# A change to a kernel

A Trainium2 kernel in Tile. Each change is traced through the code before it is run; then its result is given, and at the end why.

## The inputs

From the reference program:

~~~python
kernel_name = 'mk_flamingo_gated_d2_seqx_r4_0fbf85'
~~~

The reference program's inputs, by name, type and shape:

~~~text
x: float32 [4, 512, 256]
ctx_1024: float32 [4, 512, 256]
g_xattn: float32 [2]
g_ffn: float32 [2]
L0_xattn_Wq: float32 [256, 256]
L0_xattn_bq: float32 [256]
L0_xattn_Wk: float32 [256, 256]
L0_xattn_bk: float32 [256]
L0_xattn_Wv: float32 [256, 256]
L0_xattn_bv: float32 [256]
L0_xattn_Wo: float32 [256, 256]
L0_xattn_bo: float32 [256]
L0_ffn_W1: float32 [1024, 256]
L0_ffn_b1: float32 [1024]
L0_ffn_W2: float32 [256, 1024]
L0_ffn_b2: float32 [256]
L1_xattn_Wq: float32 [256, 256]
L1_xattn_Wk: float32 [256, 256]
L1_xattn_Wv: float32 [256, 256]
L1_ffn_W_router: float32 [256, 4]
L1_ffn_W1: float32 [4, 256, 1024]
L1_ffn_b1: float32 [4, 1024]
L1_ffn_Wo: float32 [1024, 256]
L1_ffn_bo: float32 [256]
L1_ffn_ln_gamma: float32 [256]
L1_ffn_ln_beta: float32 [256]
~~~

## The kernel

This version passes the check below. Parts that the changes do not touch are left out, as marked.

~~~python
from contextlib import ExitStack
import numpy as np
import concourse.bass as bass
import concourse.tile as tile
from concourse import mybir
from concourse.bass import ts
from concourse.masks import make_identity
from concourse._compat import with_exitstack
F32 = mybir.dt.float32
U32 = mybir.dt.uint32
AF = mybir.ActivationFunctionType
ALU = mybir.AluOpType
AX = mybir.AxisListType
PSUM = bass.MemoryType.PSUM
ET = mybir.EngineType
P = 128
B, S, D = 4, 512, 256
H, DK = 16, 16
NT = S // P
NC = D // P
HG = 4
HP = 32
VW = DK + 1
FF, NF = 1024, 8
NE = 4
SCALE = 1.0 / np.sqrt(DK)
DECAY = 0.1
TT = B * NT
T_FULL = 9
T_ALL = TT + NE - 1
LEAD = 6
SLOT = 3.1
SPARE = (DK, 0)
@with_exitstack
def flamingo_kernel(ctx: ExitStack, tc: tile.TileContext, t: dict, out: bass.AP):
# ... lines 36 to 39 left out
    const = ctx.enter_context(tc.tile_pool(name="const", bufs=1))
    wts = ctx.enter_context(tc.tile_pool(name="wts", bufs=2))
    dram = ctx.enter_context(tc.tile_pool(name="dram", bufs=1, space=bass.MemoryType.DRAM))
    sml = ctx.enter_context(tc.tile_pool(name="sml", bufs=4))
    ps = ctx.enter_context(tc.tile_pool(name="ps", bufs=8, space=PSUM))
    def bank_psum(name):
        return ps.tile([P, 512], F32, tag="bank", name=name)
    x = [const.tile([P, NT, D], F32, tag=f"x{b}", name=f"x{b}") for b in range(B)]
    cT = [const.tile([P, NC, S], F32, tag=f"cT{b}", name=f"cT{b}") for b in range(B)]
    def load_x(b):
        nc.sync.dma_start(out=x[b], in_=t["x"][b].rearrange("(n p) d -> p n d", p=P))
    def load_c(b, eng):
        eng.dma_start(out=cT[b], in_=t["ctxT"][b].rearrange("(c p) s -> p c s", p=P))
    def load_attn(layer):
        got = {}
        for src in ("wk", "wv", "wq"):
            w = const.tile([P, NC, D], F32, tag=src, name=f"{src}{layer}")
            nc.sync.dma_start(out=w, in_=t[f"{src}{layer}"].rearrange("(c p) f -> p c f", p=P))
            got[src] = w
        return got
    cols = const.tile([P, 3 * NC + 2 + 4 * NT], F32, tag="cols", name="cols")
# ... lines 61 to 68 left out
    gates = const.tile([P, 4], F32, tag="gates", name="gates")
# ... lines 70 to 72 left out
    rows = const.tile([P, 5, D], F32, tag="rows", name="rows")
    nc.sync.dma_start(out=rows, in_=t["rows"].partition_broadcast(P))
    bo0, b20, bo1, gam1, bet1 = (rows[:, i, :] for i in range(5))
    wo0 = const.tile([P, NC, D], F32, tag="wo0", name="wo0")
    nc.sync.dma_start(out=wo0, in_=t["wo0"].rearrange("(c p) f -> p c f", p=P))
    b10 = const.tile([P, NF], F32, tag="b10", name="b10")
    nc.sync.dma_start(out=b10, in_=t["b10"])
    def weight_place(name):
        return wts.tile([P, NC * FF + NF], F32, tag="wff", name=name)
# ... lines 82 to 89 left out
    wr = const.tile([P, NC, HP], F32, tag="wr", name="wr")
    nc.sync.dma_start(out=wr, in_=t["wr"].rearrange("(c p) e -> p c e", p=P))
    ident = const.tile([P, P], F32, tag="ident", name="ident")
    make_identity(nc, ident)
    power = const.tile([P, NT], F32, tag="power", name="power")
    nc.gpsimd.memset(power, -0.5)
    warm = const.tile([P, 1], F32, tag="warm", name="warm")
    nc.scalar.activation(warm, power[:, 0:1], AF.Exp)
    att = tc.tile_pool(name="att", bufs=2)
    act = att.__enter__()
    kpos = act.tile([P, S], F32, tag="q2", name="kpos")
# ... lines 101 to 103 left out
    bqk = const.tile([P, 2, NC, 2], F32, tag="bqk", name="bqk")
    kext = {}
    def query_key_biases():
        for i in range(2):
            for e in range(2):
                nc.vector.tensor_scalar_mul(bqk[:, i, :, e], qkb[:, i, :], half[:, e : e + 1])
    def key_rows(tt, e, eng):
        kx = wts.tile([P, S], F32, tag="xg", name=f"kx{tt}{e}", bufs=4)
        beta = sml.tile([P, NT], F32, tag="beta", name=f"beta{tt}{e}")
        eng.tensor_scalar(beta, ext[:, e, 1, :], bqk[:, 1, tt, e : e + 1], None, ALU.add)
        for kt in range(NT):
            eng.tensor_scalar(
                kx[:, ts(kt, P)], kpos[:, ts(kt, P)], ext[:, e, 0, kt : kt + 1],
                beta[:, kt : kt + 1], ALU.mult, ALU.add,
            )
        kext[tt, e] = kx
    tok = sml.tile([P, NT], F32, tag="tokpos", name="tokpos", bufs=1)
# ... lines 121 to 123 left out
    m_sb = [[], []]
    def maxima_places(layer):
        for e in range(2):
            m = act.tile([P, NT, HG, HP], F32, tag=f"m{layer}{e}", name=f"m{layer}{e}", bufs=1)
            nc.gpsimd.memset(m, 0.0)
            if layer == 0:
                for n in range(NT):
                    r = SPARE[e] + 1 + n
                    nc.gpsimd.memset(m[:, n, :, r : r + 1], -1.0)
                    nc.gpsimd.tensor_copy(
                        m[:, n, :, r + NT : r + NT + 1],
                        tok[:, n : n + 1].unsqueeze(1).to_broadcast([P, HG, 1]),
                    )
            m_sb[layer].append(m)
    def counting(shape, pattern, base, up, name):
        c = const.tile([P, *shape], F32, tag=name, name=name)
        nc.gpsimd.iota(
            c, pattern=pattern, base=base, channel_multiplier=up,
            allow_small_or_imprecise_dtypes=True,
        )
        return c
    dec = const.tile([P, P], F32, tag="dec", name="dec")
    tg = const.tile([P, 4], F32, tag="tg", name="tg")
    gx0, gx1, gf0, gf1 = (tg[:, i : i + 1] for i in range(4))
# ... lines 148 to 150 left out
    def decay():
        nc.scalar.activation(tg, gates, AF.Tanh)
        nc.scalar.activation(dec, dec, AF.Abs)
        nc.scalar.activation(dec, dec, AF.Exp, scale=-DECAY)
    VC = H * VW + HP - VW
    v_sb = []
    def value_places(i):
        v = act.tile([P, NT, VC + 1], F32, tag=f"v{i}", name=f"v{i}", bufs=1)
        nc.gpsimd.memset(v, 0.0)
        vh = v[:, :, 0 : H * VW].rearrange("p n (h w) -> p n h w", w=VW)
        for n in range(NT):
            nc.gpsimd.memset(vh[:, n, :, DK : DK + 1], 1.0)
        v_sb.append((v, vh))
    kone = const.tile([P, 2], F32, tag="kone", name="kone")
    ones = const.tile([P, P], F32, tag="ones", name="ones")
    before = const.tile([P, P], F32, tag="before", name="before")
    order = const.tile([P, NT, NE], F32, tag="order", name="order")
    made = {}
    count = const.tile([P, TT + 1, NE], F32, tag="count", name="count")
    def other_constants():
        nc.gpsimd.memset(kone, 1.0)
        nc.gpsimd.tensor_tensor(kone, kone, half, ALU.subtract)
        nc.gpsimd.memset(ones, 1.0)
        nc.gpsimd.memset(before, 1.0)
        nc.gpsimd.affine_select(
            before, before, pattern=[[1, P]], base=-1, channel_multiplier=-1,
            compare_op=ALU.is_ge, fill=0.0,
        )
        for e in range(NE):
            nc.gpsimd.memset(order[:, :, e : e + 1], float(NE - e))
        made["from_one"] = counting([P], [[1, P]], 1, 0, "from_one")
        made["tiles_of"] = counting([TT], [[P, TT]], 0, 0, "tiles_of")
        made["token"] = counting([TT], [[P, TT]], 1, 1, "token")
        made["part"] = counting([1], [[0, 1]], 0, 1, "part")
        made["below"] = const.tile([P, NE + 1, NE], F32, tag="below", name="below")
        nc.gpsimd.memset(made["below"], 0.0)
        for e in range(1, NE + 1):
            nc.gpsimd.memset(made["below"][:, e, 0:e], float(P))
        nc.gpsimd.memset(count[:, 0, :], 0.0)
        for row, g in ((b20, gf0), (gam1, gf1), (bet1, gf1)):
            nc.gpsimd.tensor_scalar(row, row, g, None, ALU.mult)
    def output_bias():
        bvm = wts.tile([P, 512], F32, tag="h", name="bvm", bufs=8)[:, 0 : NC * P]
        bvm = bvm.rearrange("p (c m) -> p c m", c=NC)
        nc.gpsimd.tensor_copy(bvm, bvc.unsqueeze(2).to_broadcast([P, NC, P]))
        pb = bank_psum("pbv")[:, 0:D]
        for c in range(NC):
            nc.tensor.matmul(
                pb, lhsT=bvm[:, c, :], rhs=wo0[:, c, :], start=(c == 0), stop=(c == NC - 1)
            )
        nc.vector.tensor_tensor(bo0, bo0, pb, ALU.add)
        nc.gpsimd.tensor_scalar(bo0, bo0, gx0, None, ALU.mult)
    def quantize(flat, name):
        thr = sml.tile([P, 2], F32, tag="qthr", name=f"qthr_{name}")
        part = sml.tile([P, 4], F32, tag="qpart", name=f"qpart_{name}")
        def totals():
            for i in range(4):
                dump = wts.tile([P, 512], F32, tag="h", name=f"abs_{name}{i}", bufs=8)
                nc.scalar.activation(dump, flat[:, ts(i, 512)], AF.Abs, accum_out=part[:, i : i + 1])
        def total():
            nc.vector.tensor_reduce(part[:, 0:1], part, AX.X, ALU.add)
        def limits():
            tot = bank_psum(f"qtot_{name}")
            nc.tensor.matmul(tot[:, 0:1], lhsT=ones, rhs=part[:, 0:1], start=True, stop=True)
            mean = sml.tile([P, 1], F32, tag="qmean", name=f"qmean_{name}")
            nc.vector.tensor_scalar(mean, tot[:, 0:1], 1.0 / (D * FF), 1e-5, ALU.mult, ALU.add)
            nc.vector.tensor_scalar(thr[:, 0:1], mean, 0.5, None, ALU.mult)
            nc.vector.tensor_scalar(thr[:, 1:2], mean, -0.5, None, ALU.mult)
        negs = {}
        def under(i):
            def run():
                negs[i] = wts.tile([P, 512], F32, tag="h", name=f"neg_{name}{i}", bufs=8)
                nc.gpsimd.tensor_scalar(negs[i], flat[:, ts(i, 512)], thr[:, 1:2], None, ALU.is_lt)
            return run
        def over(i):
            def run():
                w = flat[:, ts(i, 512)]
                nc.vector.scalar_tensor_tensor(w, w, thr[:, 0:1], negs[i], ALU.is_gt, ALU.subtract)
            return run
# ... lines 230 to 234 left out
    def layernorm(src, dst, eps, name, eng=None, sums=False, meanwhile=None):
        mv = sml.tile([P, NT, 2], F32, tag="mv", name=f"mv_{name}")
        var, rstd, fix, off = (
            sml.tile([P, NT], F32, tag=v, name=f"{v}_{name}") for v in ("var", "rstd", "fix", "off")
        )
        def half_stats(n0):
            for n in range(n0, n0 + NT // 2):
                st = sml.tile([P, 6], F32, tag="st", name=f"st_{name}{n}")
                nc.vector.bn_stats(st, src[:, n, :])
                nc.vector.bn_aggr(mv[:, n, :], st)
        def sum_stats():
            tot = sml.tile([P, 2, NT], F32, tag="tot", name=f"tot_{name}", bufs=1)
            dump = wts.tile([P, D], F32, tag="h", name=f"dump_{name}", bufs=8)
            for n in range(NT):
                nc.scalar.activation(dump, src[:, n, :], AF.Identity, accum_out=tot[:, 0, n : n + 1])
            nc.gpsimd.tensor_scalar(off, tot[:, 0, :], -1.0 / D, None, ALU.mult)
            for n in range(NT):
                nc.scalar.activation(
                    dump, src[:, n, :], AF.Square, bias=off[:, n : n + 1],
                    accum_out=tot[:, 1, n : n + 1],
                )
            nc.gpsimd.tensor_scalar(var, tot[:, 1, :], 1.0 / D, eps, ALU.mult, ALU.add)
        def deviations():
            if not sums:
                (nc.vector if meanwhile else nc.gpsimd).tensor_scalar(
                    var, mv[:, :, 1], eps, None, ALU.add
                )
            nc.gpsimd.tensor_tensor(rstd, var, power, ALU.pow)
            if meanwhile:
                meanwhile()
            g = nc.vector if meanwhile else nc.gpsimd
            g.tensor_tensor(fix, rstd, rstd, ALU.mult)
            g.tensor_tensor(fix, fix, var, ALU.mult)
            g.tensor_scalar(fix, fix, -0.5, 1.5, ALU.mult, ALU.add)
            g.tensor_tensor(rstd, rstd, fix, ALU.mult)
            if eng is None:
                if not sums:
                    nc.gpsimd.tensor_scalar(off, mv[:, :, 0], -1.0, None, ALU.mult)
                nc.gpsimd.tensor_tensor(off, off, rstd, ALU.mult)
        def first():
            if not sums:
                half_stats(0)
        def second():
            sum_stats() if sums else half_stats(NT // 2)
            deviations()
        def rows_(dst=dst):
            for n in range(NT):
                r = rstd[:, n : n + 1]
                if eng is None:
                    nc.scalar.activation(
                        dst[:, n, :], src[:, n, :], AF.Identity, bias=off[:, n : n + 1], scale=r
                    )
                else:
                    eng.tensor_scalar(
                        dst[:, n, :], src[:, n, :], mv[:, n, 0:1], r, ALU.subtract, ALU.mult
                    )
        return first, second, rows_
    def transposed(src, dst, name, alone=False):
        for c in range(NC):
            pt = bank_psum(f"pt_{name}{c}")
            for n in range(NT):
                nc.tensor.transpose(pt[:, ts(n, P)], src[:, n, ts(c, P)], ident)
            (nc.scalar.copy if alone or c == 0 else nc.vector.tensor_copy)(dst[:, c, :], pt)
    def residual(b, n0, operand, chunks, w, g, name):
        py = bank_psum(f"py_{name}{n0}").rearrange("p (j d) -> p j d", d=D)
        for n in range(2):
            for c in range(chunks):
                nc.tensor.matmul(
                    py[:, n, :], lhsT=operand(c, n0 + n), rhs=w[:, c, :],
                    start=(c == 0), stop=(c == chunks - 1),
                )
        xs = x[b][:, n0 : n0 + 2, :]
        nc.vector.scalar_tensor_tensor(xs, py, g, xs, ALU.mult, ALU.add)
    groups = [(layer, b, g // 2, g % 2) for layer in range(2) for b in range(B) for g in range(4)]
    xTs, qs, ks, q2s, pos, os_ = {}, {}, {}, {}, {}, {}
    ps_exp = {}
    def prepare(layer, b, eng=None, meanwhile=None):
        nm = f"a{layer}_{b}"
        st = {}
        def stats():
            st["xn"] = act.tile([P, NT, D], F32, tag="xn", name=f"xn_{nm}")
            first, st["more"], st["rows"] = layernorm(
                x[b], st["xn"], 1e-5, nm, eng, (layer, b) == (0, 1), meanwhile
            )
            first()
        def more_stats():
            st["more"]()
        def norm():
            st["rows"]()
        def turn():
            xTs[layer, b] = act.tile([P, NC, S], F32, tag="xT", name=f"xT_{nm}", bufs=3)
            transposed(st["xn"], xTs[layer, b], nm, layer == 0 and b > 0)
        def values(n0):
            def run():
                wv = attn_w[layer]["wv"]
                vh = v_sb[b % 2][1]
                pv = bank_psum(f"pv{nm}{n0}")
                for n in range(2):
                    for c in range(NC):
                        nc.tensor.matmul(
                            pv[:, ts(n, D)], lhsT=cT[b][:, c, ts(n0 + n, P)], rhs=wv[:, c, :],
                            start=(c == 0), stop=(c == NC - 1),
                        )
                if layer == 0:
                    nc.scalar.copy(
                        vh[:, n0 : n0 + 2, :, 0:DK], pv.rearrange("p (n h d) -> p n h d", n=2, d=DK)
                    )
                    return
                for n in range(2):
                    to = vh[:, n0 + n, :, 0:DK]
                    of = pv[:, ts(n, D)].rearrange("p (h d) -> p h d", d=DK)
                    if n == 0:
                        nc.scalar.activation(to, of, AF.Relu)
                    else:
                        nc.vector.tensor_scalar(to, of, 0.0, None, ALU.max)
            return run
        return (
            [(stats, 0, 0), (more_stats, 0, 1), (norm, 0, 1), (turn, 0.9, 1)],
            [(values(0), 1.75, 0), (values(2), 1.75, 0)],
        )
    def project(layer, b, tt):
        nm = f"{layer}_{b}{tt}"
        def product(w, src, name):
            pp = bank_psum(f"{name}{nm}")
            for c in range(NC):
                nc.tensor.matmul(
                    pp, lhsT=attn_w[layer][w][:, c, ts(tt, P)], rhs=src[:, c, :],
                    start=(c == 0), stop=(c == NC - 1),
                )
            return pp
        def key_half(pk, e):
            k = act.tile([P, S], F32, tag="k", name=f"k{nm}{e}", bufs=5)
            h = half[:, e : e + 1]
            if layer == 0:
                nc.vector.scalar_tensor_tensor(k, pk, h, kext[tt, e], ALU.mult, ALU.add)
            elif e == 0:
                nc.scalar.activation(k, pk, AF.Relu, bias=kone[:, e : e + 1], scale=h)
            else:
                nc.vector.tensor_scalar(k, pk, h, kone[:, e : e + 1], ALU.mult, ALU.max)
            ks[layer, b, tt, e] = k
        def keys(between=None):
            pk = product("wk", cT[b], "pk")
            if between:
                between()
                key_half(pk, 0)
                return lambda: key_half(pk, 1)
            for e in range(2):
                key_half(pk, e)
        def queries():
            pq = product("wq", xTs[layer, b], "pq")
            for e in range(2):
                q = act.tile([P, S], F32, tag="q", name=f"q{nm}{e}", bufs=4)
                h = half[:, e : e + 1]
                if layer == 0:
                    nc.scalar.activation(q, pq, AF.Identity, bias=bqk[:, 0, tt, e : e + 1], scale=h)
                elif e == 0:
                    nc.scalar.activation(q, pq, AF.Relu, scale=h)
                else:
                    nc.vector.tensor_scalar(q, pq, h, 0.0, ALU.mult, ALU.max)
                qs[layer, b, tt, e] = q
        return [(keys, 1.75, 1), (queries, 1.75, 0)]
    def score(out_, lhs, rhs, i, n):
        r = slice(i * HP, (i + 1) * HP)
        nc.tensor.matmul(out_, lhsT=lhs[r, ts(n, P)], rhs=rhs[r, :], start=True, stop=True)
    def maxima(v, pair):
        g = groups[v // NT]
        n = v % NT
        pm = [bank_psum(f"pm{v}{pair}{i}") for i in range(2)]
        for i in range(2):
            score(pm[i], qs[g], ks[g], 2 * pair + i, n)
        m = m_sb[g[0]][g[3]]
        r = SPARE[g[3]]
        def drain():
            for i in range(2):
                nc.vector.tensor_reduce(m[:, n, 2 * pair + i, r : r + 1], pm[i], AX.X, ALU.max)
        return drain
    def weights(u, pair):
        g = groups[u // NT]
        kt = u % NT
        psc = [bank_psum(f"psc{u}{pair}{i}") for i in range(2)]
        for i in range(2):
            score(psc[i], ks[g], q2s[g], 2 * pair + i, kt)
        def drain():
            p = act.tile([P, 2, S], F32, tag="p", name=f"p{u}{pair}", bufs=10)
            for i in range(2):
                nc.scalar.activation(p[:, i, :], psc[i], AF.Exp, scale=SCALE)
            if g[0] == 0:
                d = p[:, :, ts(kt, P)]
                nc.gpsimd.tensor_tensor(d, d, dec.unsqueeze(1).to_broadcast([P, 2, P]), ALU.mult)
            ps_exp[u, pair] = p
        return drain
    def scores(u, vs):
        ms = [(maxima, v, pair) for v in vs for pair in range(2)]
        ws = [(weights, u, 1 - pair) for pair in range(2)] if 0 <= u < n_units else []
        while ms or ws:
            if ms and ws:
                quad = [ms.pop(0), ws.pop(0)]
            else:
                left = ms or ws
                quad = [left.pop(0), left.pop(0)]
            for drain in [f(w, pair) for f, w, pair in quad]:
                drain()
    def weighted(s):
        layer, b, tt, e = groups[s]
        po = bank_psum(f"po{s}")
        for kt in range(NT):
            for i in range(HG):
                c0 = (8 * tt + 2 * i + e) * VW
                nc.tensor.matmul(
                    po[i * HP : (i + 1) * HP, :], lhsT=v_sb[b % 2][0][:, kt, c0 : c0 + HP],
                    rhs=ps_exp[NT * s + kt, i // 2][:, i % 2, :],
                    start=(kt == 0), stop=(kt == NT - 1),
                )
        pos[s] = act.tile([P, S], F32, tag="oT", name=f"oT{s}")
        nc.scalar.copy(pos[s], po)
    def turned(shifted, divided):
        if shifted is not None:
            g = groups[shifted]
            m = m_sb[g[0]][g[3]]
            pm = bank_psum(f"pmT{shifted}")
            for n in range(NT):
                nc.tensor.transpose(pm[:, ts(n, P)], m[:, n].rearrange("p h w -> p (h w)"), ident)
            q2s[g] = act.tile([P, S], F32, tag="q2", name=f"q2_{shifted}")
            nc.vector.tensor_tensor(q2s[g], qs[g], pm, ALU.subtract)
        if divided is not None:
            layer, b, tt, e = groups[divided]
            pn = bank_psum(f"pn{divided}")
            for n in range(NT):
                nc.tensor.transpose(pn[:, ts(n, P)], pos[divided][:, ts(n, P)], ident)
            pn = pn.rearrange("p (n h w) -> p n h w", h=HG, w=HP)
            rec = sml.tile([P, NT, HG], F32, tag="rec", name=f"rec{divided}")
            nc.vector.reciprocal(rec, pn[:, :, :, DK])
            if layer == 1:
                nc.vector.tensor_scalar_mul(rec, rec, gx1)
            if (tt, e) == (0, 0):
                os_[layer, b] = act.tile([P, NT, D], F32, tag="o", name=f"o{layer}_{b}")
            ov = os_[layer, b].rearrange("p n (t i e d) -> p n t i e d", t=NC, i=HG, e=2)
            nc.vector.tensor_tensor(
                ov[:, :, tt, :, e, :], pn[:, :, :, 0:DK],
                rec.unsqueeze(3).to_broadcast([P, NT, HG, DK]), ALU.mult,
            )
            if layer == 1:
                eng = nc.vector if b >= B - 2 and (tt, e) == (1, 1) else nc.gpsimd
                xv = x[b].rearrange("p n (t i e d) -> p n t i e d", t=NC, i=HG, e=2)[:, :, tt, :, e, :]
                eng.tensor_tensor(xv, xv, ov[:, :, tt, :, e, :], ALU.add)
    def ffn0(b):
        st = {}
        def turn_o():
            st["oT"] = act.tile([P, NC, S], F32, tag="xT", name=f"oTT{b}", bufs=3)
            nc.gpsimd.tensor_tensor(
                x[b], x[b], bo0.unsqueeze(1).to_broadcast([P, NT, D]), ALU.add
            )
            transposed(os_[0, b], st["oT"], f"o{b}", True)
        def product(n0):
            return lambda: residual(
                b, n0, lambda c, n: st["oT"][:, c, ts(n, P)], NC, wo0, gx0, f"wo{b}"
            )
        def stats():
            first, st["more"], st["rows"] = layernorm(x[b], None, 1e-5, f"f0_{b}")
            first()
        def more_stats():
            st["more"]()
        def norm():
            st["xn"] = act.tile([P, NT, D], F32, tag="xn", name=f"xn_f0_{b}")
            st["rows"](st["xn"])
            nc.gpsimd.tensor_tensor(
                x[b], x[b], b20.unsqueeze(1).to_broadcast([P, NT, D]), ALU.add
            )
        def turn():
            st["xT"] = act.tile([P, NC, S], F32, tag="xT", name=f"xTf0_{b}", bufs=3)
            transposed(st["xn"], st["xT"], f"f0_{b}")
        def hidden(f):
            def run():
                ph = bank_psum(f"ph{b}{f}")
                for c in range(NC):
                    nc.tensor.matmul(
                        ph, lhsT=w1q[:, c, ts(f, P)], rhs=st["xT"][:, c, :],
                        start=(c == 0), stop=(c == NC - 1),
                    )
                h = st["h", f] = wts.tile([P, S], F32, tag="h", name=f"h{b}{f}", bufs=8)
                if f % 2 == 0:
                    nc.scalar.activation(h, ph, AF.Relu, bias=b10[:, f : f + 1])
                else:
                    nc.vector.tensor_scalar(h, ph, b10[:, f : f + 1], 0.0, ALU.add, ALU.max)
            return run
        def output(n2):
            return lambda: residual(
                b, n2, lambda c, n: st["h", c][:, ts(n, P)], NF, w2q, gf0, f"f0{b}"
            )
        return (
            [
                (turn_o, 0.9, 0), (product(0), 1.75, 1), (product(2), 1.75, 0), (stats, 0, 1),
                (more_stats, 0, 1),
            ],
            [
                (norm, 0, 0), (turn, 0.9, 1), *((hidden(f), 1.75, int(f == 0)) for f in range(NF)),
                (output(0), 3.45, 1), (output(2), 3.45, 0),
            ],
        )
    rows_d = dram.tile([B * S, 2 * D], F32, tag="rows_d", name="rows_d")
    onehot = const.tile([P, TT, NE], F32, tag="onehot", name="onehot")
    rank = const.tile([P, TT, NE], F32, tag="rank", name="rank")
    taken = const.tile([P, NE], F32, tag="taken", name="taken")
    get = const.tile([P, T_ALL], U32, tag="get", name="get")
    put = const.tile([P, T_ALL], U32, tag="put", name="put")
    wrow = const.tile([P, T_ALL], U32, tag="wrow", name="wrow")
    def route(b, eng=None):
        st = {}
        def stats():
            st["xn"] = act.tile([P, NT, D], F32, tag="xn", name=f"xn_f1_{b}")
            first, st["more"], st["rows"] = layernorm(
                x[b], st["xn"], 1e-5, f"f1_{b}", eng
            )
            first()
        def more_stats():
            st["more"]()
        def norm():
            st["rows"]()
            (eng or nc.gpsimd).tensor_tensor(
                x[b], x[b], bet1.unsqueeze(1).to_broadcast([P, NT, D]), ALU.add
            )
            rd = rows_d[b * S : (b + 1) * S, :].rearrange("(n p) d -> p n d", p=P)
            nc.sync.dma_start(out=rd[:, :, 0:D], in_=st["xn"])
            nc.sync.dma_start(out=rd[:, :, D : 2 * D], in_=x[b])
        def turn():
            st["xT"] = act.tile([P, NC, S], F32, tag="xT", name=f"xTf1_{b}", bufs=3)
            transposed(st["xn"], st["xT"], f"f1_{b}")
        def products():
            plT = bank_psum(f"plT{b}")[:, 0:P]
            for c in range(NC):
                for n in range(NT):
                    nc.tensor.matmul(
                        plT[n * HP : (n + 1) * HP, :], lhsT=wr[:, c, :], rhs=st["xT"][:, c, ts(n, P)],
                        start=(c == 0), stop=(c == NC - 1),
                    )
            st["lT"] = const.tile([P, P], F32, tag="dec", name=f"lT{b}")
            nc.scalar.copy(st["lT"], plT)
        def logits():
            plg = bank_psum(f"plg{b}")[:, 0:P]
            nc.tensor.transpose(plg, st["lT"], ident)
            plg = plg.rearrange("p (n e) -> p n e", e=HP)[:, :, 0:NE]
            top = sml.tile([P, NT], F32, tag="top", name=f"top{b}")
            nc.vector.tensor_reduce(top, plg, AX.X, ALU.max)
            oh = onehot[:, ts(b, NT), :]
            nc.vector.tensor_tensor(oh, plg, top.unsqueeze(2).to_broadcast([P, NT, NE]), ALU.is_ge)
            nc.vector.tensor_tensor(oh, oh, order, ALU.mult)
            nc.vector.tensor_reduce(top, oh, AX.X, ALU.max)
            nc.vector.tensor_tensor(oh, oh, top.unsqueeze(2).to_broadcast([P, NT, NE]), ALU.is_equal)
        def ranks():
            prk = bank_psum(f"prk{b}")[:, 0 : 2 * NT * NE].rearrange(
                "p (i n e) -> p i n e", i=2, e=NE
            )
            oh = onehot[:, ts(b, NT), :]
            for i, m in enumerate((before, ones)):
                nc.tensor.matmul(prk[:, i], lhsT=m, rhs=oh, start=True, stop=True)
            for n in range(NT):
                k = b * NT + n
                nc.vector.tensor_tensor(count[:, k + 1, :], count[:, k, :], prk[:, 1, n, :], ALU.add)
            nc.vector.tensor_tensor(
                rank[:, ts(b, NT), :], prk[:, 0], count[:, b * NT : (b + 1) * NT, :], ALU.add
            )
        return [
            (stats, 0, 0), (more_stats, 0, 1), (norm, 0, 1), (turn, 0.9, 1), (products, 0.6, 1),
            (logits, 0.2, 1), (ranks, 0.5, 1),
        ]
    def dispatch(second):
        tiles = (TT, T_ALL - T_FULL) if second else ((B - 1) * NT, T_FULL)
        K, T = tiles
        j0 = T_FULL if second else 0
        nm = f"d{int(second)}"
        st = {}
        def small(shape, tag):
            return sml.tile([P, *shape], F32, tag=f"d_{tag}", name=f"{tag}_{nm}", bufs=1)
        def across(v, *shape):
            return v.to_broadcast([P, *shape])
        def lists():
            left = small([NE], "left")
            if second:
                nc.vector.tensor_tensor(left, count[:, K, :], taken, ALU.subtract)
            else:
                nc.vector.tensor_scalar(left, count[:, K, :], float(1 - P), None, ALU.add)
            more = small([NE, TT], "more")
            nc.vector.tensor_tensor(
                more, across(left.unsqueeze(2), NE, TT), across(made["tiles_of"].unsqueeze(1), NE, TT), ALU.is_gt
            )
            n_of = small([NE], "n_of")
            nc.vector.tensor_reduce(n_of, more, AX.X, ALU.add)
            part = small([NE + 1, NE], "part")
            nc.vector.tensor_tensor(part, made["below"], across(n_of.unsqueeze(1), NE + 1, NE), ALU.mult)
            ends = small([NE + 1], "ends")
            nc.vector.tensor_reduce(ends, part, AX.X, ALU.add)
            first = ends[:, 0:NE]
            if second:
                first = small([NE], "first")
                nc.vector.tensor_tensor(first, ends[:, 0:NE], taken, ALU.subtract)
            else:
                nc.vector.tensor_scalar(ends, ends, float(P * T), None, ALU.min)
                nc.vector.tensor_tensor(taken, ends[:, 1 : NE + 1], ends[:, 0:NE], ALU.subtract)
            st.update(ends=ends, first=first)
        def token_places():
            ends, first = st["ends"], st["first"]
            at = small([TT, NE], "at")[:, 0:K, :]
            nc.vector.tensor_tensor(at, rank[:, 0:K, :], across(first.unsqueeze(1), K, NE), ALU.add)
# ... lines 638 to 665 left out
        def by_expert():
            ends = st["ends"]
            past = small([T_ALL - T_FULL, NE - 1], "past")[:, 0:T, :]
            nc.vector.tensor_tensor(
                past, across(made["tiles_of"][:, 0:T].unsqueeze(2), T, NE - 1),
                across(ends[:, 1:NE].unsqueeze(1), T, NE - 1), ALU.is_ge,
            )
            ex = small([T_ALL - T_FULL], "ex")[:, 0:T]
            nc.vector.tensor_reduce(ex, past, AX.X, ALU.add)
            nc.vector.tensor_scalar(
                wrow[:, j0 : j0 + T], ex, float(P), made["part"][:, 0:1], ALU.mult, ALU.add
            )
        def picked(k0):
            def run():
                pool, tag, bufs = (act, "oT", 2) if second else (wts, "xg", 4)
                sel = pool.tile([P, 4, P], F32, tag=tag, name=f"sel_{nm}{k0}", bufs=bufs)
                nc.vector.tensor_tensor(
                    sel, across(made["from_one"].unsqueeze(1), 4, P),
                    across(st["row1"][:, k0 : k0 + 4].unsqueeze(2), 4, P), ALU.is_equal,
                )
                st["sel", k0] = sel
            return run
        def gathered(k0):
            def run():
                pid = bank_psum(f"pid_{nm}{k0}")[:, 0:T]
                for k in range(4):
                    nc.tensor.matmul(
                        pid, lhsT=st["sel", k0][:, k, :], rhs=st["tid"][:, k0 + k, :],
                        start=(k == 0), stop=(k == 3),
                    )
                if k0 == 0:
                    st["pid"] = small([T_ALL - T_FULL], "pid")[:, 0:T]
                    nc.vector.tensor_copy(st["pid"], pid)
                else:
                    nc.vector.tensor_tensor(st["pid"], st["pid"], pid, ALU.add)
                if k0 + 4 == K:
                    nc.vector.tensor_scalar(
                        get[:, j0 : j0 + T], st["pid"], 1.0, -1.0, ALU.max, ALU.add
                    )
                    none = small([T_ALL - T_FULL], "none")[:, 0:T]
                    nc.vector.tensor_scalar(
                        none, st["pid"], 0.0, float(2 * B * S), ALU.is_equal, ALU.mult
                    )
                    nc.vector.scalar_tensor_tensor(
                        put[:, j0 : j0 + T], st["pid"], -1.0, none, ALU.add, ALU.add
                    )
# ... lines 712 to 719 left out
    def fetch_rows(j):
        have = (B if j >= T_FULL else B - 1) * S
        xg[j] = wts.tile([P, 2 * D], F32, tag="xg", name=f"xg{j}", bufs=4)
        nc.gpsimd.indirect_dma_start(
            out=xg[j], out_offset=None, in_=rows_d[0:have, :],
            in_offset=bass.IndirectOffsetOnAxis(ap=get[:, j : j + 1], axis=0),
            bounds_check=have - 1, oob_is_err=False,
        )
    def fetch_weights(j):
        if j % 5 < 2:
            wg[j] = weight_place(f"wg{j}")
        else:
            wg[j] = act.tile([P, NC * FF + NF], F32, tag="wg", name=f"wg{j}", bufs=3)
        nc.gpsimd.indirect_dma_start(
            out=wg[j], out_offset=None, in_=t["w1e"],
            in_offset=bass.IndirectOffsetOnAxis(ap=wrow[:, j : j + 1], axis=0),
            bounds_check=NE * P - 1, oob_is_err=False,
        )
    n_units = len(groups) * NT
    chains = []
    def chain(steps, start, end, *after):
        last = [end] * len(steps)
        for i in range(len(steps) - 2, -1, -1):
            last[i] = last[i + 1] - max(steps[i + 1][2], 1 if steps[i][1] and steps[i + 1][1] else 0)
        c = dict(steps=list(zip(steps, last)), ready=start, after=after, done=None)
        chains.append(c)
        return c
    def first_unit(layer, b):
        return 4 * NT * (B * layer + b)
    ffn = head = None
    ffns = []
    for b in range(B):
        first, rest = ffn0(b)
        end = first_unit(1, b) - 15
        head = chain(first, 4 * NT * (b + 1) + 3, 4 * NT * (b + 1) + 9, head)
        ffn = chain(rest, 0, end, head, ffn)
        ffns.append(ffn)
    for layer in range(2):
        for b in range(B):
            u0 = first_unit(layer, b)
            lead, values = prepare(layer, b)
            if (layer, b) == (0, 1):
                early_none, early, early_rows, turn_1 = (job for job, *_ in lead)
                turned_1 = chain([*values, (turn_1, 0.9, 4)], -NT + 1, 4)
                chain(project(layer, b, 0), 5, u0 - LEAD - 2, turned_1)
            elif u0:
                chain(
                    [*lead, *project(layer, b, 0)], u0 - 14, u0 - LEAD - 2,
                    ffns[b] if layer else None,
                )
                chain(values, u0 - 8, u0 + 2)
            chain(project(layer, b, 1), max(u0 - 4, 0), u0)
    (totals1, *_), *quant1 = quantize(w1f, "w1")
    (totals2, *_), *quant2 = quantize(w2f, "w2")
    quant = chain(quant1, 4, 17)
    chain(quant2, 12, 29, quant)
    chain([(output_bias, 0.9, 0)], 6, 14)
    fetches = [
        (lambda j=j, f=f: f(j), 0, 0)
        for f, j in (
            (fetch_rows, 0), (fetch_weights, 0), (fetch_rows, 1), (fetch_weights, 1), (fetch_rows, 2),
# ... lines 781 to 783 left out
    for b in range(B - 1):
        u0 = first_unit(1, b + 1)
        if b < B - 2:
            chain(route(b), u0 + 4, u0 + 13)
        else:
            heads, *rest = dispatch(False)
            heads[0] = (heads[0][0], 0, 0)
            chain([*route(b), *heads, *sum(rest, []), *fetches], u0 + 2, n_units - 5)
    def slot(u):
        used = 0.0
        if u >= NT and u % NT == 0:
            weighted(u // NT - 1)
            used += 3.5
        if u % NT == 2 and u > 0:
            s = u // NT
            turned(s + 1 if s + 1 < len(groups) else None, s - 1 if s > 0 else None)
            used += 1.0
        while True:
            can = []
            for c in chains:
                if not c["steps"] or c["ready"] > u:
                    continue
                if any(a and (a["steps"] or a["done"] >= u) for a in c["after"]):
                    continue
                (job, cost, _), last = c["steps"][0]
                if last <= u or cost == 0 or used + cost / 2 < SLOT:
                    can.append((last, len(can), c))
            if not can:
                return
            c = min(can, key=lambda i: i[:2])[2]
            (job, cost, _), last = c["steps"].pop(0)
            job()
            used += cost
            c["done"] = u
            if c["steps"]:
                c["ready"] = u + c["steps"][0][0][2]
    xs, hs, ys = {}, {}, {}
    def turn_tile(j):
        pt = bank_psum(f"ptx{j}")[:, 0 : NC * P]
        for c in range(NC):
            nc.tensor.transpose(pt[:, ts(c, P)], xg[j][:, ts(c, P)], ident)
        xs[j] = wts.tile([P, NC, P], F32, tag="xs", name=f"xs{j}", bufs=2)
        copy = nc.vector.tensor_copy if j < 2 else nc.scalar.copy
        copy(xs[j], pt.rearrange("p (c n) -> p c n", c=NC))
    maxima_places(0)
    value_places(0)
    query_key_biases()
    lead, values = prepare(0, 0, nc.vector, lambda: key_rows(0, 0, nc.vector))
    keys, queries = project(0, 0, 0)
    for job, *_ in lead[:3]:
# ... lines 834 to 839 left out
    queries[0]()
    chain(values, -NT, -NT + 1)
    for u in range(-NT, n_units):
        if u == -NT + 1:
            key_rows(0, 1, nc.vector)
            other_half()
            early_none()
            early()
        if u == -NT + 2:
            totals1()
            early_rows()
            totals2()
        if u == 0:
            turned(0, None)
            other_constants()
        if u == 4:
            maxima_places(1)
        if u == first_unit(0, B - 1) + 1:
            attn_w.append(load_attn(1))
        if u == first_unit(1, 2) + 2:
            wo1 = [const.tile([P, NF // 2, D], F32, tag=f"cT{i}", name=f"wo1{i}") for i in range(2)]
            for i, w in enumerate(wo1):
                rw = t["wo1"][i * FF // 2 : (i + 1) * FF // 2, :]
                nc.sync.dma_start(out=w, in_=rw.rearrange("(c p) f -> p c f", p=P))
        if u == n_units - 1:
            turn_tile(0)
        vs = [u + NT] if u < 0 else [2 * u + NT, 2 * u + NT + 1] if u < LEAD - NT else [u + LEAD]
        scores(u, [v for v in vs if v < n_units])
        slot(u)
    assert not any(c["steps"] for c in chains), [c for c in chains if c["steps"]]
    def hidden_tile(j):
        w = wg[j][:, 0 : NC * FF].rearrange("p (c f) -> p c f", c=NC)
        for f2 in range(2):
            ha = wts.tile([P, NF // 2, P], F32, tag="h", name=f"ha{j}{f2}", bufs=8)
            hs[j, f2] = ha
            ph = bank_psum(f"pg{j}{f2}").rearrange("p (f n) -> p f n", n=P)
            for f in range(NF // 2):
                for c in range(NC):
                    nc.tensor.matmul(
                        ph[:, f, :], lhsT=w[:, c, ts(f2 * NF // 2 + f, P)], rhs=xs[j][:, c, :],
                        start=(c == 0), stop=(c == NC - 1),
                    )
            for f in range(NF // 2):
                fa = f2 * NF // 2 + f
                nc.scalar.activation(
                    ha[:, f, :], ph[:, f, :], AF.Gelu,
                    bias=wg[j][:, NC * FF + fa : NC * FF + fa + 1],
                )
    def output_tile(j):
        y = ys[j] = wts.tile([P, S], F32, tag="h", name=f"y{j}", bufs=8)[:, 0:D]
        nc.vector.tensor_tensor(y, xg[j][:, 0:D], bo1, ALU.add)
        py = bank_psum(f"pyf1_{j}")[:, 0:D]
        for f in range(NF):
            nc.tensor.matmul(
                py, lhsT=hs[j, f // 4][:, f % 4, :], rhs=wo1[f // 4][:, f % 4, :],
                start=(f == 0), stop=(f == NF - 1),
            )
        nc.vector.tensor_tensor(y, y, py, ALU.add)
    def norm_tile(j):
        y = ys[j]
        st = sml.tile([P, 6], F32, tag="st", name=f"st_y{j}")
        nc.vector.bn_stats(st, y)
        mv = sml.tile([P, NT, 2], F32, tag="mv", name=f"mv_y{j}")
        nc.vector.bn_aggr(mv[:, 0, :], st)
        var, rstd, fix = (sml.tile([P, NT], F32, tag=v, name=f"{v}_y{j}") for v in ("var", "rstd", "fix"))
        nc.vector.tensor_scalar(var[:, 0:1], mv[:, 0, 1:2], 1e-12, None, ALU.add)
        nc.gpsimd.tensor_tensor(rstd[:, 0:1], var[:, 0:1], power[:, 0:1], ALU.pow)
        nc.vector.scalar_tensor_tensor(y, y, mv[:, 0, 0:1], gam1, ALU.subtract, ALU.mult)
        nc.vector.scalar_tensor_tensor(
            fix[:, 0:1], rstd[:, 0:1], var[:, 0:1], rstd[:, 0:1], ALU.mult, ALU.mult
# ... lines 910 to 913 left out
            y, y, rstd[:, 0:1], xg[j][:, D : 2 * D], ALU.mult, ALU.add
        )
    def put_tile(j):
        nc.gpsimd.indirect_dma_start(
            out=out.rearrange("b s d -> (b s) d"),
            out_offset=bass.IndirectOffsetOnAxis(ap=put[:, j : j + 1], axis=0),
            in_=ys.pop(j), in_offset=None, bounds_check=B * S - 1, oob_is_err=False,
        )
    last = len(groups) - 1
    hidden_tile(0)
    weighted(last)
    turn_tile(1)
    turned(None, last)
    att.__exit__(None, None, None)
    act = ctx.enter_context(tc.tile_pool(name="moe", bufs=2))
    fetch_weights(2)
    fetch_weights(3)
    stats3, more3, norm3, turn3, products3, logits3, ranks3 = (job for job, *_ in route(B - 1, nc.vector))
    (lists, token_places, by_tile), sels, (by_expert,), sums = (
        [job for job, *_ in part] for part in dispatch(True)
    )
    stats3()
    more3()
    norm3()
    early = {
# ... lines 939 to 942 left out
    for j in range(1, T_ALL + 2):
# ... lines 944 to 956 left out
        if j + 3 < T_ALL:
            assert j + 3 < T_FULL or not (early or late)
            fetch_rows(j + 3)
            fetch_weights(j + 3)
def _extra_rows():
    o = np.zeros((HG, HP, 2, 2, NT), np.float32)
    for e in range(2):
        o[:, SPARE[e], e, 1, :] = 1.0
        for n in range(NT):
            for kt in range(NT):
                o[:, SPARE[e] + 1 + n, e, 0, kt] = DECAY / SCALE * np.sign(n - kt)
                o[:, SPARE[e] + 1 + NT + n, e, 1, kt] = -DECAY / SCALE * np.sign(n - kt)
    return o.reshape(P, 2, 2, NT)
def _halves():
    o = np.zeros((HG, 2, DK, 2), np.float32)
    for e in range(2):
        o[:, e, :, e] = 1.0
    return o.reshape(P, 2)
def kernel(**inputs):
# ... lines 976 to 978 left out
    a = {
# ... lines 980 to 983 left out
        "wv0": i["L0_xattn_Wv"].T,
        "wo0": i["L0_xattn_Wo"].T,
        "wq1": i["L1_xattn_Wq"].T,
        "wk1": i["L1_xattn_Wk"].T,
# ... lines 988 to 1017 left out
    for name, v in a.items():
        arrays[f"in_{name}_dram"] = np.ascontiguousarray(v)
        aps[name] = nc.dram_tensor(f"in_{name}_dram", v.shape, F32, kind="ExternalInput").ap()
    out = nc.dram_tensor("out_dram", (B, S, D), F32, kind="ExternalOutput").ap()
# ... lines 1022 to 1026 left out
~~~

## The check

Each version is built for the chip and then run in the instruction-level simulator with its race detector on. The run must end, and the outputs must be finite and agree with the reference within bounds. A version can fail by a data race, a semaphore race, a deadlock, NaN or inf, wrong values, a read of memory that it has not written, or a refusal by the build. The simulator fills memory that was never written with NaN and refuses most reads of bytes that still belong to an earlier tile. Tile gives a tile its slot at its first write; tiles of one tag take their slots in the order in which the code first writes them, while other ready work may be reordered; a deadlock over slots is found when the kernel is built.

## Change 1, to the kernel above

~~~diff
--- before.py
+++ after.py
@@ -322,7 +322,7 @@
         def norm():
             st["rows"]()
         def turn():
-            xTs[layer, b] = act.tile([P, NC, S], F32, tag="xT", name=f"xT_{nm}", bufs=3)
+            xTs[layer, b] = act.tile([P, NC, S], F32, tag="xT", name=f"xT_{nm}", bufs=2)
             transposed(st["xn"], xTs[layer, b], nm, layer == 0 and b > 0)
         def values(n0):
             def run():
@@ -447,47 +447,61 @@
                 )
         pos[s] = act.tile([P, S], F32, tag="oT", name=f"oT{s}")
         nc.scalar.copy(pos[s], po)
-    def turned(shifted, divided):
-        if shifted is not None:
-            g = groups[shifted]
-            m = m_sb[g[0]][g[3]]
-            pm = bank_psum(f"pmT{shifted}")
-            for n in range(NT):
-                nc.tensor.transpose(pm[:, ts(n, P)], m[:, n].rearrange("p h w -> p (h w)"), ident)
-            q2s[g] = act.tile([P, S], F32, tag="q2", name=f"q2_{shifted}")
-            nc.vector.tensor_tensor(q2s[g], qs[g], pm, ALU.subtract)
-        if divided is not None:
-            layer, b, tt, e = groups[divided]
-            pn = bank_psum(f"pn{divided}")
-            for n in range(NT):
-                nc.tensor.transpose(pn[:, ts(n, P)], pos[divided][:, ts(n, P)], ident)
-            pn = pn.rearrange("p (n h w) -> p n h w", h=HG, w=HP)
-            rec = sml.tile([P, NT, HG], F32, tag="rec", name=f"rec{divided}")
-            nc.vector.reciprocal(rec, pn[:, :, :, DK])
-            if layer == 1:
-                nc.vector.tensor_scalar_mul(rec, rec, gx1)
-            if (tt, e) == (0, 0):
-                os_[layer, b] = act.tile([P, NT, D], F32, tag="o", name=f"o{layer}_{b}")
-            ov = os_[layer, b].rearrange("p n (t i e d) -> p n t i e d", t=NC, i=HG, e=2)
-            nc.vector.tensor_tensor(
-                ov[:, :, tt, :, e, :], pn[:, :, :, 0:DK],
-                rec.unsqueeze(3).to_broadcast([P, NT, HG, DK]), ALU.mult,
-            )
-            if layer == 1:
-                eng = nc.vector if b >= B - 2 and (tt, e) == (1, 1) else nc.gpsimd
-                xv = x[b].rearrange("p n (t i e d) -> p n t i e d", t=NC, i=HG, e=2)[:, :, tt, :, e, :]
-                eng.tensor_tensor(xv, xv, ov[:, :, tt, :, e, :], ALU.add)
+    def shifted(s):
+        g = groups[s]
+        m = m_sb[g[0]][g[3]]
+        pm = bank_psum(f"pmT{s}")
+        for n in range(NT):
+            nc.tensor.transpose(pm[:, ts(n, P)], m[:, n].rearrange("p h w -> p (h w)"), ident)
+        q2s[g] = act.tile([P, S], F32, tag="q2", name=f"q2_{s}")
+        nc.vector.tensor_tensor(q2s[g], qs[g], pm, ALU.subtract)
+    TB = S // HP
+    def divided_blocks(s):
+        layer, b, tt, e = groups[s]
+        turn = act.tile([P, TB, HP], F32, tag="turn", name=f"turn{s}", bufs=1)
+        nc.vector.transpose(turn.rearrange("p a w -> p (a w)"), pos[s])
+        rec = sml.tile([P, TB], F32, tag="rec", name=f"rec{s}")
+        nc.vector.reciprocal(rec, turn[:, :, DK])
+        if (tt, e) == (0, 0):
+            os_[layer, b] = act.tile([P, NC, S], F32, tag="o", name=f"o{layer}_{b}")
+        if e == 0:
+            blocks[b, tt] = act.tile([P, TB, HP], F32, tag="both", name=f"both{b}{tt}", bufs=1)
+        both = blocks[b, tt]
+        nc.vector.tensor_tensor(
+            both[:, :, e * DK : (e + 1) * DK], turn[:, :, 0:DK],
+            rec.unsqueeze(2).to_broadcast([P, TB, DK]), ALU.mult,
+        )
+        if e == 1:
+            nc.vector.transpose(os_[layer, b][:, tt, :], both.rearrange("p a w -> p (a w)"))
+    blocks = {}
+    def divided(s):
+        layer, b, tt, e = groups[s]
+        pn = bank_psum(f"pn{s}")
+        for n in range(NT):
+            nc.tensor.transpose(pn[:, ts(n, P)], pos[s][:, ts(n, P)], ident)
+        pn = pn.rearrange("p (n h w) -> p n h w", h=HG, w=HP)
+        rec = sml.tile([P, NT, HG], F32, tag="rec", name=f"rec{s}")
+        nc.vector.reciprocal(rec, pn[:, :, :, DK])
+        nc.vector.tensor_scalar_mul(rec, rec, gx1)
+        if (tt, e) == (0, 0):
+            os_[layer, b] = act.tile([P, NT, D], F32, tag="o", name=f"o{layer}_{b}")
+        ov = os_[layer, b].rearrange("p n (t i e d) -> p n t i e d", t=NC, i=HG, e=2)
+        ov = ov[:, :, tt, :, e, :]
+        nc.vector.tensor_tensor(
+            ov, pn[:, :, :, 0:DK], rec.unsqueeze(3).to_broadcast([P, NT, HG, DK]), ALU.mult
+        )
+        eng = nc.vector if b >= B - 2 and (tt, e) == (1, 1) else nc.gpsimd
+        xv = x[b].rearrange("p n (t i e d) -> p n t i e d", t=NC, i=HG, e=2)[:, :, tt, :, e, :]
+        eng.tensor_tensor(xv, xv, ov, ALU.add)
     def ffn0(b):
         st = {}
-        def turn_o():
-            st["oT"] = act.tile([P, NC, S], F32, tag="xT", name=f"oTT{b}", bufs=3)
+        def output_biases():
             nc.gpsimd.tensor_tensor(
                 x[b], x[b], bo0.unsqueeze(1).to_broadcast([P, NT, D]), ALU.add
             )
-            transposed(os_[0, b], st["oT"], f"o{b}", True)
         def product(n0):
             return lambda: residual(
-                b, n0, lambda c, n: st["oT"][:, c, ts(n, P)], NC, wo0, gx0, f"wo{b}"
+                b, n0, lambda c, n: os_[0, b][:, c, ts(n, P)], NC, wo0, gx0, f"wo{b}"
             )
         def stats():
             first, st["more"], st["rows"] = layernorm(x[b], None, 1e-5, f"f0_{b}")
@@ -501,7 +515,7 @@
                 x[b], x[b], b20.unsqueeze(1).to_broadcast([P, NT, D]), ALU.add
             )
         def turn():
-            st["xT"] = act.tile([P, NC, S], F32, tag="xT", name=f"xTf0_{b}", bufs=3)
+            st["xT"] = act.tile([P, NC, S], F32, tag="xT", name=f"xTf0_{b}", bufs=2)
             transposed(st["xn"], st["xT"], f"f0_{b}")
         def hidden(f):
             def run():
@@ -523,7 +537,7 @@
             )
         return (
             [
-                (turn_o, 0.9, 0), (product(0), 1.75, 1), (product(2), 1.75, 0), (stats, 0, 1),
+                (output_biases, 0, 0), (product(0), 1.75, 2), (product(2), 1.75, 0), (stats, 0, 1),
                 (more_stats, 0, 1),
             ],
             [
@@ -557,7 +571,7 @@
             nc.sync.dma_start(out=rd[:, :, 0:D], in_=st["xn"])
             nc.sync.dma_start(out=rd[:, :, D : 2 * D], in_=x[b])
         def turn():
-            st["xT"] = act.tile([P, NC, S], F32, tag="xT", name=f"xTf1_{b}", bufs=3)
+            st["xT"] = act.tile([P, NC, S], F32, tag="xT", name=f"xTf1_{b}", bufs=2)
             transposed(st["xn"], st["xT"], f"f1_{b}")
         def products():
             plT = bank_psum(f"plT{b}")[:, 0:P]
@@ -751,7 +765,7 @@
     for b in range(B):
         first, rest = ffn0(b)
         end = first_unit(1, b) - 15
-        head = chain(first, 4 * NT * (b + 1) + 3, 4 * NT * (b + 1) + 9, head)
+        head = chain(first, 4 * NT * (b + 1), 4 * NT * (b + 1) + 8, head)
         ffn = chain(rest, 0, end, head, ffn)
         ffns.append(ffn)
     for layer in range(2):
@@ -796,8 +810,14 @@
             used += 3.5
         if u % NT == 2 and u > 0:
             s = u // NT
-            turned(s + 1 if s + 1 < len(groups) else None, s - 1 if s > 0 else None)
-            used += 1.0
+            if s + 1 < len(groups):
+                shifted(s + 1)
+                used += 0.5
+            if s > 0 and groups[s - 1][0] == 1:
+                divided(s - 1)
+                used += 0.5
+        if u % NT == 1 and u > NT and groups[u // NT - 1][0] == 0:
+            divided_blocks(u // NT - 1)
         while True:
             can = []
             for c in chains:
@@ -850,7 +870,7 @@
             early_rows()
             totals2()
         if u == 0:
-            turned(0, None)
+            shifted(0)
             other_constants()
         if u == 4:
             maxima_places(1)
@@ -923,7 +943,7 @@
     hidden_tile(0)
     weighted(last)
     turn_tile(1)
-    turned(None, last)
+    divided(last)
     att.__exit__(None, None, None)
     act = ctx.enter_context(tc.tile_pool(name="moe", bufs=2))
     fetch_weights(2)
~~~

### Trace

1. Hunks in order.
 - `prepare.turn`: tag "xT" goes from bufs 3 to 2.
 - `turned` is split into `shifted` (maxima, q2) and `divided` (layer 1). New `divided_blocks` for layer 0 uses tags "turn" and "both" (one buffer each), "rec", and "o" as [P, NC, S].
 - `turn_o` becomes `output_biases`. The "oTT" tile and its banks go, and `product` reads `os_[0, b]`.
 - `ffn0.turn` and `route.turn`: "xT" bufs 2.
 - The head chain's first delay becomes 2; its start and end go from +3/+9 to +0/+8.
 - `slot`: new calls and costs. The u == 0 call and the tail call are renamed.

2. Layout of `divided_blocks`. The Trainium skill's VectorE page says the transpose works as independent 32×32 blocks. `pos[s]` has row 32i+w and column 32a+r, so `turn[32i+r, a, w]` is `pos[32i+w, 32a+r]`. Denominators sit at w = DK = 16, and `rec` takes them. `both` gets columns e·16+d. The second transpose puts feature 32i+16e+d on partitions, chunk tt, column = token. The old view "p n (t i e d)" gave feature 128t+32i+16e+d, so `os_[0, b][:, c, ts(n, P)]` is the same lhsT that "oTT" held. Both operands are SBUF, F32, 128×512, with both dims multiples of 32.

3. Are "turn" and "both" fully written before they are read? `weighted` writes four 32-row strips of po and copies all 128 rows, so `turn` is full and finite. `both` gets columns 0:16 at e = 0 and 16:32 at e = 1, and the transpose runs only at e = 1. `groups` varies e fastest, so the next `both` starts after that transpose. The single buffers close, and `blocks` is bound before the first call.

4. Timing of `os_`. The last layer 0 group of batch b is s = 4b+3, and `divided_blocks(s)` runs at u = 16(b+1)+1. The head is ready at 16(b+1), its bias step can run there, and delay 2 puts `product(0)` at 16(b+1)+2 or later. Written before read. First trip: u = 5 calls s = 0. Last: u = 65 calls s = 15. `divided` starts at u = 70 with s = 16, reaches s = 30 at u = 126, and the tail does 31. No group is lost. `output_bias` is forced by u = 14, before the first bias add at 16.

5. Space: "turn" and "both" add 16·32·4 = 2048 bytes each, and "xT" loses one slot of 2·512·4 = 4096 bytes. The sum does not grow.

6. Question: are at most two "xT" tiles live in code order? The users are the prepare tile (turn to `project(…, 1)` queries), the ffn tile (turn to `hidden(7)`) and the route tile (turn to `products`). Prepare tiles do not overlap each other: (0,1) ends by 16 and (0,2) starts at 21. The ffn chains follow one another. Through layer 0 the count is two. Routes add a third from u = 84, so the position of ffn0(3) then must be found.

7. Chains by hand. A 1.75 job fits while used + 0.875 < 3.1, so a unit with u%4 = 1 or 3 takes two, u%4 = 2 takes one, u%4 = 0 (used 3.5) takes none unless forced. Quantizer costs are in left-out lines; taken as near 0, since more cost only delays the ffn.
 - ffn0(0): head done 21, norm 22, turn 23. Hidden 0 at 26, 1–2 at 27, 3 at 30, 4–5 at 31, 6–7 at 33. Outputs 37 and 41.
 - ffn0(1): norm 42, turn 43. Hidden 46, 47, 47, 49, 49, 51, 53, 55. Outputs 57 and 58. The (1,0) prepare turn is at 53, and (0,3) ended at 45: two live.
 - ffn0(2): norm 59, turn 62. Hidden 63, 63, 65, 65, 67, 69, 71, 73. Outputs 74 and 75. The (1,1) turn is at 69, and (1,0) ended at 61: two live.
 - ffn0(3): norm 76. At 77 the keys and queries of (1,1) fill the slot; at 78 `values(2)` leaves 2.75, and 2.75+0.45 is over. Turn at 79. Hidden 0–1 at 81, 2 at 82, 3–4 at 83.

8. Units 84 to 90. `prepare(1, 2)` is ready at 82: stats 82, more 83, norm 84. Route(0) is ready at 84 (end 93): stats 84, more 85, norm 86.
 - u = 85: the (1,2) turn (last 86) costs 0.9, then `hidden(5)` reaches 2.65.
 - u = 86: 1.0 is used by `shifted` and `divided`; (1,2) keys reach 2.75.
 - u = 87: (1,2) queries (last 88) reach 1.75. The route turn (last 90) fits at 1.75+0.45 and reaches 2.65. `hidden(6)` needs 2.65+0.875 and does not fit.
 - u = 88: nothing fits.
 - u = 89: route `products` (last 91, cost 0.6) comes before `hidden(6)` (last 94).
 - u = 90: `logits`, then `hidden(7)`.
 So the code writes xTf0_3 (79), xT of (1,2) (85) and xTf1_0 (87), and xTf0_3 is still read at 89 and 90. The (1,2) tile is read until its second queries, ready at 92. Three tiles are live over two slots.

9. Does reordering rescue it? The copy into xTf1_0 needs a slot, free only after `hidden(7)` of ffn0(3) or the second (1,2) queries. The hidden matmuls need only xTf0_3 and `w1q`, so by data they could run first. But each writes a new `bank_psum` tile, tag "bank", whose tiles are first written in code order. Between them and the waiting copy stands `plT = bank_psum(f"plT{b}")`, first written by the matmul with `rhs=st["xT"]`, which is xTf1_0. Both ph tiles (89 and 90) and the later pq of (1,2) come after plT0 in that tag.

10. The circle: xTf1_0 waits for a slot; the slot waits for `hidden(6)`/`hidden(7)` (or the later queries); their banks wait for plT0's first write; plT0 waits for xTf1_0. The previous version had three "xT" slots, and these three tiles fit them. Sensitivity: two hidden jobs would have to move ahead of plT0 to break it; units 81, 82, 83, 85, 86 are full, and no hidden job fits at 87 or 88; unseen quantizer cost only pushes them later.

11. Remaining places. `shifted(0)` at u = 0 and `divided(last)` keep their bodies. `output(0)` of ffn0(0) at 37 stays after the second quantizer's end of 29, so `w2q` is complete. `by_tile`, `dispatch`, `kernel`, `norm_tile`, `quantize` and `token_places` are partly left out; nothing here rests on them beyond the stated assumption.

12. Weighing: layout, lifetimes of the new tiles, space and trip counts close. The fault is the removed third "xT" slot: route(0)'s tile cannot get memory until work queued behind its own `plT` bank has run. This is met at the build, before any value is computed. Forecast: a deadlock over slots.

Verdict before the run: it deadlocks (chance of passing: 15 in 100).

### Result

The version deadlocked.

~~~text
DeadlockException: Deadlock detected!
Tile xTf1_0_4584 (needed by I-4590, InstTensorCopy from kernel.py::297) is waiting for a slot of tag 'xT' of pool 'att' (bufs=2); all of that tag's slots are held by xT_a1_2_4461, xTf0_3_4170.
Tile psc8800_4614 (needed by I-4616, InstMatmult from kernel.py::398) is waiting for a slot of tag 'bank' of pool 'ps' (bufs=8); all of that tag's slots are held by pm9400_4597, pm9401_4598, pm9410_4610, pm9411_4611, psc8810_4601, psc8811_4602, pt_f1_00_4585, pt_f1_01_4591.
If the tiles on a line above must be live at the same time, raise bufs= for their tag or give some of them another tag.
  line 1042, in kernel: with tile.TileContext(nc) as tc:
~~~

## Trying a fix

Steps 8 to 10 found that xT_a1_2 and xTf0_3 hold both "xT" slots and xTf1_0 waits; the message adds that psc8800 waits behind eight banks. Route's tile needs memory outside "xT". Layer 1 keeps one "o" tile live of two slots, each also 4096 bytes; a third "xT" slot would cost more space.

~~~diff
--- before.py
+++ after.py
@@ -572,5 +572,5 @@
             nc.sync.dma_start(out=rd[:, :, D : 2 * D], in_=x[b])
         def turn():
-            st["xT"] = act.tile([P, NC, S], F32, tag="xT", name=f"xTf1_{b}", bufs=2)
+            st["xT"] = act.tile([P, NC, S], F32, tag="o", name=f"xTf1_{b}", bufs=2)
             transposed(st["xn"], st["xT"], f"f1_{b}")
         def products():
~~~

o1_0 ends at unit 82, o1_1 at 98, o1_2 at 114, before the next "o" tile starts at 86, 102 or 118. One such tile and one route tile fit two slots, and "xT" keeps one prepare and one ffn tile. The att total stays put. In the later pool route(3) merely renames its tag. The main risk is an error in the block transposes or in a left-out line, hidden so far because the build stopped. Chance of passing: 84 in 100.

The patched version passed the check.

The pass confirms that moving the route tile out of "xT" breaks the circle, with `bufs=2` kept there; the patched version was not run on a chip. The patch cures the fault, since the third tile now takes the spare slot of "o". It gives up the spare "o" slot: a later "o" tile may have to wait for `products`. A third "xT" slot would cost 4096 bytes more.

## Why change 1 failed

Tiles of one tag are first written in code order, which is the check's own statement. The reads that would free an "xT" slot are matmuls whose banks come after psc8800 in "bank". That tag is full, and pt_f1_00 keeps its bank until it can be copied into xTf1_0, which itself waits for the "xT" slot. The earlier kernel's three "xT" slots gave each of the three tiles memory at once, so no read had to finish first.

On a chip. The build stops while the instructions are being ordered, so no program exists and nothing reaches a chip.

The trace in hindsight. Step 8 decided it: its places at units 85 to 90 recount correctly, and the message names its three tiles.

Steps 9 and 10 close the circle through plT0. That order holds, but the build stopped earlier, at psc8800 with all 8 banks taken; the trace did not count unit 88's score banks.

Step 7 assumed quantizer costs near 0 from left-out lines; the result agrees with the later positions it derived. Step 2's layout and step 4's order are borne out by the pass of the patched version, which keeps them.

To carry over. When a change lowers `bufs` on a tag shared by several scheduled chains, run the slot scheduler through the later phases where another user joins, count the tiles still to be read, and check which bank requests stand before those reads.
